# GpSimd adjacency conversion that builds the bf16 absence penalty (`convert`) in the masked-attention kernel

A Trainium2 kernel in raw Bass, reviewed for correctness before it was run.

## The reference

~~~python
import numpy as np
import jax
import jax.numpy as jnp
def _softmax(x, axis=-1):
    return jax.nn.softmax(x, axis=axis)
def _gelu(x):
    return jax.nn.gelu(x, approximate=True)
def _silu(x):
    return jax.nn.silu(x)
def _sigmoid(x):
    return jax.nn.sigmoid(x)
def _layernorm(x, axis=-1, eps=1e-05):
    m = jnp.mean(x, axis=axis, keepdims=True)
    v = jnp.var(x, axis=axis, keepdims=True)
    return (x - m) / jnp.sqrt(v + eps)
def _scatter_add(tgt, idx, src, axis=0):
    return tgt.at[idx].add(src)
def _segment_sum(src, seg, n):
    return jax.ops.segment_sum(src, seg, n)
kernel_name = 'mk_adj_preln_d1_adj_r2_42ec4a'
def setup_inputs(seed: int=0):
    np.random.seed(seed)
    _w = jnp.asarray
    def _rec_inputs():
        import jax
        import jax.numpy as jnp
        _gk = jax.random.key(seed)
        x = -0.001003 + 1 * jax.random.normal(jax.random.fold_in(_gk, 1), (6144, 128), jnp.float32)
        _a = jax.random.bernoulli(jax.random.fold_in(_gk, 2), 0.000651042, (6144, 6144))
        adj = _a.astype(jnp.int32)
        return (x, adj)
    x, adj = _rec_inputs()
    def _L0_gnn_setup():
        import jax, jax.numpy as jnp
        import numpy as np
        M = 6144
        N = 6144
        D = 128
        TEMPERATURE = 0.07
        NEG_PAD = jnp.float32(-2 ** 32 + 1)
        key = jax.random.key(seed)
        k1, k2, k3, k4 = jax.random.split(key, 4)
        xx_anchor = jax.random.normal(k1, (M, D), dtype=jnp.float32)
        inp = jax.random.normal(k2, (N, D), dtype=jnp.float32)
        adj = (jax.random.uniform(k3, (M, N)) < 0.002).astype(jnp.int32)
        limit = jnp.sqrt(6.0 / (D + D)).astype(jnp.float32)
        weight = jax.random.uniform(k4, (D, D), minval=-limit, maxval=limit, dtype=jnp.float32)
        return {'xx_anchor': xx_anchor, 'input': inp, 'adj': adj, 'weight': weight}
    _L0_gnn_all = _L0_gnn_setup()
    _L0_gnn_in = {k: v for k, v in _L0_gnn_all.items() if k in ('input', 'weight')}
    del _L0_gnn_all
    return {'x': x, 'adj': adj, 'L0_gnn_input': _L0_gnn_in['input'], 'L0_gnn_weight': _L0_gnn_in['weight']}
def reference(x, adj, L0_gnn_input, L0_gnn_weight):
    import jax
    import jax.numpy as jnp
    def _L0_gnn_ref(xx_anchor, input, adj, weight):
        import jax, jax.numpy as jnp
        import numpy as np
        M = 6144
        N = 6144
        D = 128
        TEMPERATURE = 0.07
        NEG_PAD = jnp.float32(-2 ** 32 + 1)
        anchor_adj = jnp.einsum('md,de,ne->mn', xx_anchor, weight, input)
        scores = jnp.where(adj > 0, anchor_adj, NEG_PAD)
        atten = jax.nn.softmax(scores / TEMPERATURE, axis=1)
        return atten @ input
    h = jnp.maximum(_layernorm(x, axis=-1), 0.0)
    x = x + _L0_gnn_ref(h, L0_gnn_input, adj, L0_gnn_weight)
    return x
_drawn_inputs = setup_inputs
def setup_inputs(seed=0):
    import zlib
    import numpy as np
    out = dict(_drawn_inputs(seed))
    spreads = {}
    factors = {}
    for name, (base, spread) in spreads.items():
        noise = np.random.default_rng([zlib.crc32(name.encode()), seed]).standard_normal(out[name].shape)
        drawn = base * np.exp(spread * noise) if base else spread * noise
        out[name] = jnp.asarray(drawn.astype(out[name].dtype))
    for name, factor in factors.items():
        out[name] = (out[name] * factor).astype(out[name].dtype)
    return out
~~~

## The kernel before

This version passed the check below.

~~~python
import concourse.bass as bass
from concourse import mybir
from contextlib import ExitStack
def gnn_masked_attention_kernel(
    nc: bass.Bass,
    x: bass.AP,
    adj: bass.AP,
    nodes: bass.AP,
    weight: bass.AP,
    out: bass.AP,
):
    fp32 = mybir.dt.float32
    bf16 = mybir.dt.bfloat16
    fp16 = mybir.dt.float16
    int32 = mybir.dt.int32
    ALU = mybir.AluOpType
    ACT = mybir.ActivationFunctionType
    AX = mybir.AxisListType
    M, D = x.shape
    N = nodes.shape[0]
    P = 128
    TILES = M // P
    BLOCKS = N // P
    TURN = 512
    TURNS = N // TURN
    PER_TURN = TURN // P
    SCORE = 1024
    SCORES = N // SCORE
    CONV = 2048
    CONVS = N // CONV
    PER_CONV = CONV // SCORE
    PER_EXP = SCORE // TURN
    PARTS = 4
    PART = BLOCKS // PARTS
    PART_TURNS = TURNS // PARTS
    EXPONENT = 0xFF << 23
    NODES_TOP = 14
    LEAST_FIELD = 16
    EPS = 1e-5
    H_SCALE = 2.0 ** 12
    Y_TOP = 14
    LEAST_Y_FIELD = 101
    ABSENT = 2.0 ** 64
    TEMPERATURE = 0.07
    LOWEST = -3.0e38
    BANKS = 3
    CYCLES = 3
    CYCLE = 4
    P_TURN = {0: 0, 1: 1, 4: 2, 5: 3, 8: 4, 9: 5}
    MULTIPLIED = (2, 3, 6, 7, 10, 11)
    S_AT = {2: (1, 4), 3: (1, 5), 6: (2, 0), 7: (2, 1), 10: (2, 2), 11: (2, 3)}
    P_AT = ((0, 3), (0, 5), (1, 1))
    D_AT = ((0, 4), (1, 0), (1, 2))
    D_HALVES = 6
    P_TURNS = 6
    SUMS = 9
    EARLY = 4
    HEAD = 3
    TAIL = 5
    LAST = TILES - 1
    adj_v = adj.rearrange("(t p) n -> t p n", p=P)
    x_v = x.rearrange("(t p) d -> t p d", p=P)
    out_v = out.rearrange("(t p) d -> t p d", p=P)
    nodes_v = nodes.rearrange("(b p) d -> p b d", p=P)
    ctx = ExitStack()
    with ctx:
        def sb(name, shape, dt):
            return ctx.enter_context(nc.sbuf_tensor(name, shape, dt))
        def pb(name, shape, dt):
            return ctx.enter_context(nc.psum_tensor(name, shape, dt))
        def sem(name):
            return ctx.enter_context(nc.semaphore(name))
        yT_hi = sb("yT_hi", [P, N], fp16)
        yT_lo = sb("yT_lo", [P, N], fp16)
        v = sb("v", [P, BLOCKS, 2, D], fp16)
        nodes_raw = sb("nodes_raw", [P, BLOCKS, D], fp32)
        probs = sb("probs", [P, 2, N], fp32)
        adj_i = sb("adj_i", [P, CONVS, CONV], int32)
        absent = sb("absent", [P, CONVS, CONV], bf16)
        pT_hi = sb("pT_hi", [P, BANKS, TURN], fp16)
        pT_lo = sb("pT_lo", [P, BANKS, TURN], fp16)
        split = sb("split", [P, BANKS, 2, TURN], fp16)
        pT_dma = sb("pT_dma", [P, D_HALVES, 2 * PER_TURN, P], fp16)
        hT_hi = sb("hT_hi", [P, 2, P], fp16)
        hT_lo = sb("hT_lo", [P, 2, P], fp16)
        h = sb("h", [P, 2, D], fp32)
        x_ln = sb("x_ln", [P, 2, D], fp32)
        x_res = sb("x_res", [P, 2, D], fp32)
        fin_a = sb("fin_a", [P, 2, D], fp32)
        fin = sb("fin", [P, 2, D], fp32)
        ident = sb("ident", [P, P], fp32)
        w = sb("w", [P, D], fp32)
        wT = sb("wT", [P, D], fp32)
        minus_half = sb("minus_half", [P, 1], fp32)
        stats = sb("stats", [P, 2, 6], fp32)
        mean_var = sb("mean_var", [P, 2, 2], fp32)
        var_eps = sb("var_eps", [P, 2, 1], fp32)
        rstd = sb("rstd", [P, 2, 1], fp32)
        chunk_max = sb("chunk_max", [P, 2, SCORES], fp32)
        row_max = sb("row_max", [P, 2, 1], fp32)
        neg_max = sb("neg_max", [P, 2, 1], fp32)
        chunk_sum = sb("chunk_sum", [P, 2, SUMS], fp32)
        row_sum = sb("row_sum", [P, 2, 1], fp32)
        recip = sb("recip", [P, 2, 1], fp32)
        inv_sum = sb("inv_sum", [P, 2, 1], fp32)
        part_max = sb("part_max", [P, PARTS], fp32)
        nodes_max = sb("nodes_max", [P, 1], fp32)
        nodes_top = sb("nodes_top", [P, 1], fp32)
        field = sb("field", [P, 1], int32)
        down = sb("down", [P, 1], int32)
        scale_bits = sb("scale_bits", [P, 1], int32)
        unscale_bits = sb("unscale_bits", [P, 1], int32)
        scale = scale_bits[:, :].bitcast(fp32)
        unscale = unscale_bits[:, :].bitcast(fp32)
        w_sum = sb("w_sum", [P, 1], fp32)
        w_top = sb("w_top", [P, 1], fp32)
        y_bound = sb("y_bound", [P, 1], fp32)
        y_field = sb("y_field", [P, 1], int32)
        y_down = sb("y_down", [P, 1], int32)
        y_scale_bits = sb("y_scale_bits", [P, 1], int32)
        y_unscale_bits = sb("y_unscale_bits", [P, 1], int32)
        y_scale = y_scale_bits[:, :].bitcast(fp32)
        y_unscale = y_unscale_bits[:, :].bitcast(fp32)
        exp_scale = sb("exp_scale", [P, 1], fp32)
        spread_w = sb("spread_w", [P, P], fp32)
        spread_nodes = sb("spread_nodes", [P, P], fp32)
        nodesT = probs[:, 1, :]
        ps_s = [pb(f"ps_s{i}", [P, SCORE], fp32) for i in range(2)]
        ps_t = [pb(f"ps_t{i}", [P, TURN], fp32) for i in range(BANKS)]
        ps_o = pb("ps_o", [P, 512], fp32)
        nodes_bank = [ps_s[i][:, TURN:2 * TURN] for i in range(2)]
        y_bank = ps_t + [ps_o]
        Y_BANKS = BANKS + 1
        top_areas = [ps_t[0][:, 0:P], ps_s[0][:, 2 * P:3 * P]]
        w_in = sem("w_in")
        nodes_in = [sem(f"nodes_in{i}") for i in range(PARTS)]
        x_ln_in = [sem(f"x_ln_in{i}") for i in range(2)]
        x_res_in = [sem(f"x_res_in{i}") for i in range(2)]
        adj_in = [sem(f"adj_in{i}") for i in range(CONVS)]
        stored = [sem(f"stored{i}") for i in range(2)]
        ident_zero = sem("ident_zero")
        ident_done = sem("ident_done")
        half_done = sem("half_done")
        present_done = sem("present_done")
        absent_done = sem("absent_done")
        stats_done = sem("stats_done")
        aggr_done = sem("aggr_done")
        var_done = sem("var_done")
        rstd_done = sem("rstd_done")
        h_done = sem("h_done")
        h_turned = sem("h_turned")
        hT_hi_done = sem("hT_hi_done")
        hT_lo_done = sem("hT_lo_done")
        turned = sem("turned")
        w_turned = sem("w_turned")
        wT_done = sem("wT_done")
        nodes_turned = sem("nodes_turned")
        nodesT_done = sem("nodesT_done")
        part_max_done = sem("part_max_done")
        nodes_max_done = sem("nodes_max_done")
        nodes_top_done = sem("nodes_top_done")
        w_sum_done = sem("w_sum_done")
        w_spread = sem("w_spread")
        w_sums_turned = sem("w_sums_turned")
        w_top_done = sem("w_top_done")
        nodes_spread = sem("nodes_spread")
        nodes_tops_turned = sem("nodes_tops_turned")
        y_bound_done = sem("y_bound_done")
        y_steps = sem("y_steps")
        scale_steps = sem("scale_steps")
        turn_freed = sem("turn_freed")
        y_made = sem("y_made")
        y_hi_done = sem("y_hi_done")
        y_lo_done = sem("y_lo_done")
        v_hi_done = sem("v_hi_done")
        v_lo_done = sem("v_lo_done")
        v_scaled = sem("v_scaled")
        v_last_done = sem("v_last_done")
        scores_made = sem("scores_made")
        masked = sem("masked")
        max_done = sem("max_done")
        neg_max_done = sem("neg_max_done")
        exp_done = sem("exp_done")
        exp_d_done = sem("exp_d_done")
        turned_in = [sem(f"turned_in{i}") for i in range(D_HALVES)]
        sp_waited = sem("sp_waited")
        hi_done = sem("hi_done")
        last_hi_done = sem("last_hi_done")
        pv_done = sem("pv_done")
        sum_done = sem("sum_done")
        recip_done = sem("recip_done")
        inv_done = sem("inv_done")
        fin_a_done = sem("fin_a_done")
        fin_done = sem("fin_done")
        pool_waited = sem("pool_waited")
        dve_waited = sem("dve_waited")
        def loads(u, s):
            return u * 8 + (16 - 8 * s)
        def evac(t, n, at=None):
            if at == LAST and n >= 8:
                n -= 2
            return t * TURNS + (n + 1 + EARLY)
        def high(t, n, at=None):
            return t * TURNS + (n - CYCLE + 3 + EARLY) if at == LAST and n >= 0 else evac(t, n)
        def has(at, ahead):
            return at is None or at + ahead < TILES
        def steps(eng, step):
            for t in range(HEAD):
                step(t, t % 2, t)
            with eng.Fori(HEAD, TILES - TAIL, 2) as i:
                step(i, 1, None)
                step(i + 1, 0, None)
            for t in range(TILES - TAIL, TILES):
                step(t, t % 2, t)
        block = ctx.enter_context(nc.Block())
        @block.sync
        def _(sp):
            def load_x(u, s):
                sp.dma_start(x_ln[:, s, :], x_v[u]).then_inc(x_ln_in[s], 16)
            def load_adj(u, c):
                sp.dma_start(adj_i[:, c, :], adj_v[u][:, c * CONV:(c + 1) * CONV]).then_inc(adj_in[c], 16)
            sp.dma_start(w[:, :], weight).then_inc(w_in, 16)
            for u in range(2):
                load_x(u, u)
            for i in range(1, PARTS, 2):
                blocks = slice(i * PART, (i + 1) * PART)
                sp.dma_start(nodes_raw[:, blocks, :], nodes_v[:, blocks, :]).then_inc(nodes_in[i], 16)
            sp.wait_ge(nodes_in[PARTS - 2], 16)
            for c in range(CONVS):
                load_adj(0, c)
            sp.dma_start(x_res[:, 0, :], x_v[0]).then_inc(x_res_in[0], 16)
            for u in range(2, 4):
                sp.wait_ge(h_done, u - 1)
                load_x(u, u % 2)
            def early_adj(n):
                sp.wait_ge(present_done, n + 1)
                load_adj(n // CONVS + 1, n % CONVS)
            for n in range(2 * CONVS - 1):
                early_adj(n)
            def turn_d(u, c, g, count):
                d = c + g
                sp.wait_ge(turn_freed, count)
                sp.sem_inc(sp_waited, 1)
                if not (isinstance(u, int) and u == 0):
                    sp.wait_ge(pv_done, u * TURNS + (2 * c + g + 1 - TURNS))
                sp.sem_inc(sp_waited, 1)
                sp.dma_start_transpose(pT_dma[:, d, :, :], split[:, d % BANKS, :, :].rearrange("p s n -> p (s n)"))\
                    .then_inc(turned_in[d], 16)
            for g in range(2):
                turn_d(0, 0, g, g + 1)
            early_adj(2 * CONVS - 1)
            def step(t, par, at):
                def next_adj(c):
                    if has(at, 3):
                        sp.wait_ge(present_done, t * CONVS + (2 * CONVS + c + 1))
                        load_adj(t + 3, c)
                for g in range(2):
                    turn_d(t, 2, g, evac(t, g - 2))
                next_adj(0)
                for g in range(2):
                    turn_d(t, 4, g, evac(t, 2 + g))
                next_adj(1)
                if has(at, 4):
                    sp.wait_ge(h_done, t + 3)
                    load_x(t + 4, par)
                if has(at, 1):
                    for g in range(2):
                        turn_d(t + 1, 0, g, evac(t, 6 + g))
                next_adj(2)
                if has(at, 1):
                    if at != 0:
                        sp.wait_ge(fin_done, t)
                    s = 1 - par
                    sp.dma_start(x_res[:, s, :], x_v[t + 1]).then_inc(x_res_in[s], 16)
            steps(sp, step)
        @block.gpsimd
        def _(pool):
            nc.gpsimd.memset(ident[:, :], 0.0).then_inc(ident_zero, 1)
            nc.gpsimd.memset(minus_half[:, :], -0.5).then_inc(half_done, 1)
            pool.wait_ge(ident_zero, 1)
            nc.gpsimd.affine_select(out=ident[:, :], in_=ident[:, :], compare_op=ALU.not_equal, fill=1.0,
                                    base=0, pattern=[[-1, P]], channel_multiplier=1).then_inc(ident_done, 1)
            pool.wait_ge(half_done, 1)
            def make_h(u, s, free):
                pool.wait_ge(aggr_done, u + 1)
                pool.sem_inc(pool_waited, 1)
                nc.gpsimd.tensor_scalar(var_eps[:, s, :], mean_var[:, s, 1:2], EPS, H_SCALE ** -2, ALU.add, ALU.mult)\
                    .then_inc(var_done, 1)
                pool.wait_ge(var_done, u + 1)
                nc.gpsimd.tensor_tensor(rstd[:, s, :], var_eps[:, s, :], minus_half[:, :], ALU.pow)\
                    .then_inc(rstd_done, 1)
                pool.wait_ge(rstd_done, u + 1)
                if free:
                    pool.wait_ge(h_turned, u - 1)
                pool.sem_inc(pool_waited, 1)
                nc.gpsimd.tensor_scalar(h[:, s, :], x_ln[:, s, :], mean_var[:, s, 0:1], rstd[:, s, :],
                                        ALU.subtract, ALU.mult).then_inc(h_done, 1)
            def convert(u, c, free):
                pool.wait_ge(adj_in[c], u * 16 + 16)
                if free:
                    pool.wait_ge(masked, u * SCORES + (PER_CONV * (c + 1) - SCORES))
                pool.sem_inc(pool_waited, 1)
                nc.gpsimd.tensor_scalar(absent[:, c, :], adj_i[:, c, :], 1.0, 0.0, ALU.min, ALU.max)\
                    .then_inc(present_done, 1)
                pool.wait_ge(present_done, u * CONVS + c + 1)
                pool.sem_inc(pool_waited, 1)
                nc.gpsimd.tensor_scalar(absent[:, c, :], absent[:, c, :], -ABSENT, ABSENT, ALU.mult, ALU.add)\
                    .then_inc(absent_done, 1)
            make_h(0, 0, False)
            make_h(1, 1, False)
            for c in range(CONVS):
                convert(0, c, False)
            make_h(2, 0, True)
            for c in range(CONVS):
                convert(1, c, True)
            convert(2, 0, True)
            blocks = slice((PARTS - 1) * PART, PARTS * PART)
            pool.wait_ge(scale_steps, 4)
            pool.wait_ge(v_hi_done, PARTS)
            nc.gpsimd.tensor_scalar(nodes_raw[:, blocks, :], nodes_raw[:, blocks, :], scale, 1.0, ALU.mult, ALU.mult)\
                .then_inc(v_scaled, 1)
            pool.wait_ge(v_scaled, 1)
            nc.gpsimd.tensor_tensor(v[:, blocks, 1, :], nodes_raw[:, blocks, :], v[:, blocks, 0, :], ALU.subtract)\
                .then_inc(v_last_done, 1)
            def step(t, par, at):
                if has(at, 2):
                    convert(t + 2, 1, True)
                    convert(t + 2, 2, True)
                if has(at, 3):
                    make_h(t + 3, 1 - par, True)
                    convert(t + 3, 0, True)
            steps(pool, step)
        @block.scalar
        def _(act):
            def hi_h(u, s):
                act.wait_ge(h_turned, u + 1)
                if not (isinstance(u, int) and u < 2):
                    act.wait_ge(scores_made, u * SCORES - SCORES)
                nc.scalar.activation(hT_hi[:, s, :], ps_s[s if isinstance(u, int) and u < 2 else 0][:, 0:P],
                                     ACT.Relu).then_inc(hT_hi_done, 1)
            def exp_p(u, s, c):
                act.wait_ge(neg_max_done, u + 1)
                part = probs[:, s, c * SCORE:(c + 1) * SCORE]
                nc.scalar.activation(part, part, ACT.Exp, bias=neg_max[:, s, :], scale=exp_scale[:, :],
                                     accum_out=chunk_sum[:, s, c // 2:c // 2 + 1]).then_inc(exp_done, 1)
            def exp_d(u, s, c, g, n, free):
                d = c + g
                col = (2 * c + g) * TURN
                act.wait_ge(neg_max_done, u + 1)
                if free is not None:
                    act.wait_ge(turn_freed, free)
                nc.scalar.activation(ps_t[n % BANKS][:, :], probs[:, s, col:col + TURN], ACT.Exp,
                                     bias=neg_max[:, s, :], scale=exp_scale[:, :],
                                     accum_out=chunk_sum[:, s, 3 + d:4 + d]).then_inc(exp_d_done, 1)
            def hi_d(u, c, g, n):
                d = c + g
                act.wait_ge(exp_d_done, u * D_HALVES + (d + 1))
                if d >= BANKS:
                    act.wait_ge(turned_in[d - BANKS], u * 16 + 16)
                elif not (isinstance(u, int) and u == 0):
                    act.wait_ge(turned_in[d + BANKS], u * 16)
                nc.scalar.activation(split[:, d % BANKS, 0, :], ps_t[n % BANKS][:, :], ACT.Copy)\
                    .then_inc(hi_done, 1)
            def v_hi(i):
                if i == 0:
                    act.wait_ge(scale_steps, 4)
                blocks = slice(i * PART, (i + 1) * PART)
                nc.scalar.activation(v[:, blocks, 0, :], nodes_raw[:, blocks, :], ACT.Copy, scale=scale)\
                    .then_inc(v_hi_done, 1)
            def hi_p(t, k, at):
                if at == LAST:
                    return
                p = P_TURN[k]
                act.wait_ge(turned, t * P_TURNS + (p + 1))
                if p >= BANKS:
                    act.wait_ge(pv_done, t * TURNS + (MULTIPLIED[p - BANKS] + 1))
                elif at != 0:
                    act.wait_ge(pv_done, t * TURNS + (MULTIPLIED[p + BANKS] + 1 - TURNS))
                nc.scalar.activation(pT_hi[:, p % BANKS, :], ps_t[k % BANKS][:, :], ACT.Copy).then_inc(hi_done, 1)
            for i in range(0, PARTS, 2):
                blocks = slice(i * PART, (i + 1) * PART)
                act.dma_start(nodes_raw[:, blocks, :], nodes_v[:, blocks, :]).then_inc(nodes_in[i], 16)
            for k in range(TURNS):
                act.wait_ge(nodes_turned, k + 1)
                nc.scalar.activation(nodesT[:, k * TURN:(k + 1) * TURN], nodes_bank[k % 2], ACT.Copy)\
                    .then_inc(nodesT_done, 1)
                if k == 2 * PART_TURNS - 1:
                    for u in range(2):
                        hi_h(u, u)
            act.wait_ge(y_steps, 3)
            for k in range(TURNS):
                act.wait_ge(y_made, k + 1)
                nc.scalar.activation(yT_hi[:, k * TURN:(k + 1) * TURN], y_bank[k % Y_BANKS][:, :], ACT.Copy,
                                     scale=y_scale).then_inc(y_hi_done, 1)
                if k >= 5 and k % 2 == 1:
                    v_hi((k - 5) // 2)
            for g in range(2):
                exp_d(0, 0, 0, g, g - 4, None)
            for g in range(2):
                hi_d(0, 0, g, g - 4)
            exp_p(0, 0, 1)
            for g in range(2):
                exp_d(0, 0, 2, g, g - 2, 1 if g else None)
            for g in range(2):
                hi_d(0, 2, g, g - 2)
            def step(t, par, at):
                nxt = 1 - par
                for z in range(CYCLES):
                    hi_p(t, CYCLE * z, at)
                    ahead, c = P_AT[z]
                    if has(at, ahead):
                        exp_p(t + ahead, (par + ahead) % 2, c)
                    hi_p(t, CYCLE * z + 1, at)
                    if z == 0 and at != 0:
                        act.wait_ge(fin_done, t)
                        act.dma_start(out_v[t - 1], fin[:, nxt, :]).then_inc(stored[nxt], 16)
                    ahead, c = D_AT[z]
                    if has(at, ahead):
                        s = (par + ahead) % 2
                        for g in range(2):
                            n = CYCLE * z + 2 + g
                            exp_d(t + ahead, s, c, g, n, evac(t, n - BANKS))
                        if z == 0 and has(at, 2):
                            hi_h(t + 2, par)
                        for g in range(2):
                            hi_d(t + ahead, c, g, CYCLE * z + 2 + g)
                    elif z == 0 and has(at, 2):
                        hi_h(t + 2, par)
            steps(act, step)
            act.wait_ge(fin_done, TILES)
            last = (TILES - 1) % 2
            act.dma_start(out_v[TILES - 1], fin[:, last, :]).then_inc(stored[last], 16)
            for s in range(2):
                act.wait_ge(stored[s], 16 * (TILES // 2))
        @block.vector
        def _(dve):
            def x_stats(u, s):
                dve.wait_ge(x_ln_in[s], loads(u, s))
                nc.vector.bn_stats(stats[:, s, :], x_ln[:, s, :]).then_inc(stats_done, 1)
                dve.wait_ge(stats_done, u + 1)
                dve.sem_inc(dve_waited, 1)
                nc.vector.bn_aggr(mean_var[:, s, :], stats[:, s, :]).then_inc(aggr_done, 1)
            def lo_h(u, s, area):
                dve.wait_ge(hT_hi_done, u + 1)
                nc.vector.scalar_tensor_tensor(out=hT_lo[:, s, :], in0=area[:, 0:P], scalar=0.0,
                                               in1=hT_hi[:, s, :], op0=ALU.max, op1=ALU.subtract)\
                    .then_inc(hT_lo_done, 1)
            def mask(u, s, j):
                dve.wait_ge(absent_done, u * CONVS + (j // PER_CONV + 1))
                dve.wait_ge(scores_made, u * SCORES + (j + 1))
                dve.sem_inc(dve_waited, 1)
                c, part = j // PER_CONV, j % PER_CONV
                nc.vector.tensor_tensor_reduce(
                    out=probs[:, s, j * SCORE:(j + 1) * SCORE],
                    in0=ps_s[j % 2][:, :], in1=absent[:, c, part * SCORE:(part + 1) * SCORE],
                    scale=1.0, scalar=LOWEST, op0=ALU.subtract, op1=ALU.max,
                    accum_out=chunk_max[:, s, j:j + 1]).then_inc(masked, 1)
            def find_max(u, s):
                dve.wait_ge(masked, u * SCORES + SCORES)
                nc.vector.tensor_reduce(row_max[:, s, :], chunk_max[:, s, :], AX.X, ALU.max).then_inc(max_done, 1)
                dve.wait_ge(max_done, u + 1)
                nc.vector.tensor_scalar(neg_max[:, s, :], row_max[:, s, :], exp_scale[:, :], -1.0, ALU.mult, ALU.mult)\
                    .then_inc(neg_max_done, 1)
            def lo_p(t, k, at):
                n, p = k, P_TURN[k]
                if at == LAST:
                    dve.wait_ge(turned, t * P_TURNS + (p + 1))
                    dve.wait_ge(pv_done, t * TURNS + (MULTIPLIED[p - BANKS] + 1 - (0 if p >= BANKS else TURNS)))
                    nc.vector.tensor_copy(pT_hi[:, p % BANKS, :], ps_t[n % BANKS][:, :]).then_inc(last_hi_done, 1)
                    dve.wait_ge(last_hi_done, p + 1)
                else:
                    dve.wait_ge(hi_done, evac(t, n, at))
                nc.vector.tensor_tensor(pT_lo[:, p % BANKS, :], ps_t[n % BANKS][:, :], pT_hi[:, p % BANKS, :],
                                        ALU.subtract).then_inc(turn_freed, 1)
            def lo_d(c, g, n, count):
                d = c + g
                dve.wait_ge(hi_done, count)
                nc.vector.tensor_tensor(split[:, d % BANKS, 1, :], ps_t[n % BANKS][:, :], split[:, d % BANKS, 0, :],
                                        ALU.subtract).then_inc(turn_freed, 1)
            def invert_sum(u, s):
                dve.wait_ge(exp_done, u * 3 + 3)
                dve.wait_ge(exp_d_done, u * D_HALVES + D_HALVES)
                nc.vector.reduce_sum(row_sum[:, s, :], chunk_sum[:, s, :], AX.X).then_inc(sum_done, 1)
                dve.wait_ge(sum_done, u + 1)
                nc.vector.reciprocal(recip[:, s, :], row_sum[:, s, :]).then_inc(recip_done, 1)
                dve.wait_ge(recip_done, u + 1)
                nc.vector.tensor_scalar(inv_sum[:, s, :], recip[:, s, :], unscale, None, ALU.mult)\
                    .then_inc(inv_done, 1)
            def finish(u, s, free):
                dve.wait_ge(inv_done, u + 1)
                dve.wait_ge(x_res_in[s], loads(u, s))
                dve.wait_ge(pv_done, u * TURNS + TURNS)
                nc.vector.scalar_tensor_tensor(out=fin_a[:, s, :], in0=ps_o[:, 0:D], scalar=inv_sum[:, s, :],
                                               in1=x_res[:, s, :], op0=ALU.mult, op1=ALU.add)\
                    .then_inc(fin_a_done, 1)
                dve.wait_ge(fin_a_done, u + 1)
                if free:
                    dve.wait_ge(stored[s], loads(u - 2, s))
                nc.vector.scalar_tensor_tensor(out=fin[:, s, :], in0=ps_o[:, D:2 * D], scalar=inv_sum[:, s, :],
                                               in1=fin_a[:, s, :], op0=ALU.mult, op1=ALU.add)\
                    .then_inc(fin_done, 1)
            def y_lo(k):
                dve.wait_ge(y_hi_done, k + 1)
                cols = slice(k * TURN, (k + 1) * TURN)
                nc.vector.scalar_tensor_tensor(out=yT_lo[:, cols], in0=y_bank[k % Y_BANKS][:, :], scalar=y_scale,
                                               in1=yT_hi[:, cols], op0=ALU.mult, op1=ALU.subtract)\
                    .then_inc(y_lo_done, 1)
            def v_lo(i):
                dve.wait_ge(v_hi_done, i + 1)
                dve.wait_ge(scale_steps, 4)
                blocks = slice(i * PART, (i + 1) * PART)
                nc.vector.scalar_tensor_tensor(out=v[:, blocks, 1, :], in0=nodes_raw[:, blocks, :], scalar=scale,
                                               in1=v[:, blocks, 0, :], op0=ALU.mult, op1=ALU.subtract)\
                    .then_inc(v_lo_done, 1)
            def y_scales():
                dve.wait_ge(w_top_done, 1)
                dve.wait_ge(nodes_top_done, 1)
                nc.vector.tensor_tensor(y_bound[:, :], nodes_top[:, :], w_top[:, :], ALU.mult)\
                    .then_inc(y_bound_done, 1)
                dve.wait_ge(y_bound_done, 1)
                nc.vector.tensor_scalar(y_field[:, :], y_bound[:, :].bitcast(int32), EXPONENT, None,
                                        ALU.bitwise_and).then_inc(y_steps, 1)
                dve.wait_ge(y_steps, 1)
                nc.vector.tensor_scalar(y_down[:, :], y_field[:, :], float(LEAST_Y_FIELD << 23),
                                        float((2 * 127 + Y_TOP) << 23), ALU.max, ALU.subtract).then_inc(y_steps, 1)
                dve.wait_ge(y_steps, 2)
                nc.vector.tensor_scalar(y_scale_bits[:, :], y_down[:, :], -1.0, None, ALU.mult).then_inc(y_steps, 1)
                nc.vector.tensor_scalar(y_unscale_bits[:, :], y_field[:, :], float(LEAST_Y_FIELD << 23),
                                        float(Y_TOP << 23), ALU.max, ALU.subtract).then_inc(y_steps, 1)
                dve.wait_ge(y_steps, 4)
                nc.vector.tensor_scalar(exp_scale[:, :], y_unscale, 1.0 / (H_SCALE * TEMPERATURE), None, ALU.mult)\
                    .then_inc(y_steps, 1)
            def nodes_scale():
                nc.vector.tensor_scalar(field[:, :], nodes_top[:, :].bitcast(int32), EXPONENT, None,
                                        ALU.bitwise_and).then_inc(scale_steps, 1)
                dve.wait_ge(scale_steps, 1)
                nc.vector.tensor_scalar(down[:, :], field[:, :], float(LEAST_FIELD << 23),
                                        float((2 * 127 + NODES_TOP) << 23), ALU.max, ALU.subtract)\
                    .then_inc(scale_steps, 1)
                nc.vector.tensor_scalar(unscale_bits[:, :], field[:, :], float(LEAST_FIELD << 23),
                                        float(NODES_TOP << 23), ALU.max, ALU.subtract).then_inc(scale_steps, 1)
                dve.wait_ge(scale_steps, 3)
                nc.vector.tensor_scalar(scale_bits[:, :], down[:, :], -1.0, None, ALU.mult)\
                    .then_inc(scale_steps, 1)
            def find_part_max(i):
                dve.wait_ge(nodes_in[i], 16)
                nc.vector.tensor_reduce(part_max[:, i:i + 1], nodes_raw[:, i * PART:(i + 1) * PART, :], AX.XY,
                                        ALU.max, apply_absolute_value=True).then_inc(part_max_done, 1)
            dve.wait_ge(w_in, 16)
            nc.vector.tensor_reduce(w_sum[:, :], w[:, :], AX.X, ALU.add, apply_absolute_value=True)\
                .then_inc(w_sum_done, 1)
            dve.wait_ge(ident_done, 1)
            dve.wait_ge(w_sum_done, 1)
            nc.vector.tensor_scalar(spread_w[:, :], ident[:, :], 0.0, w_sum[:, :], ALU.mult, ALU.add)\
                .then_inc(w_spread, 1)
            dve.wait_ge(w_turned, 1)
            nc.vector.tensor_copy(wT[:, :], ps_o[:, 0:D]).then_inc(wT_done, 1)
            x_stats(0, 0)
            x_stats(1, 1)
            dve.wait_ge(w_sums_turned, 1)
            nc.vector.tensor_reduce(w_top[:, :], top_areas[0], AX.X, ALU.max).then_inc(w_top_done, 1)
            for i in range(PARTS):
                find_part_max(i)
                if i == 2:
                    for u in range(2):
                        lo_h(u, u, ps_s[u])
            dve.wait_ge(part_max_done, PARTS)
            nc.vector.reduce_max(nodes_max[:, :], part_max[:, :], AX.X).then_inc(nodes_max_done, 1)
            dve.wait_ge(nodes_max_done, 1)
            nc.vector.tensor_scalar(spread_nodes[:, :], ident[:, :], 0.0, nodes_max[:, :], ALU.mult, ALU.add)\
                .then_inc(nodes_spread, 1)
            dve.wait_ge(nodes_tops_turned, 1)
            nc.vector.tensor_reduce(nodes_top[:, :], top_areas[1], AX.X, ALU.max).then_inc(nodes_top_done, 1)
            y_scales()
            for k in range(TURNS):
                y_lo(k)
                if k == 1:
                    nodes_scale()
                if k == 7:
                    x_stats(2, 0)
                if k >= 5 and k % 2 == 1:
                    mask(0, 0, (k - 5) // 2)
            mask(0, 0, SCORES - 2)
            mask(0, 0, SCORES - 1)
            find_max(0, 0)
            for j in range(2):
                mask(1, 1, j)
            for g in range(2):
                lo_d(0, g, g - 4, g + 1)
            mask(1, 1, 2)
            v_lo(0)
            mask(1, 1, 3)
            def step(t, par, at):
                nxt = 1 - par
                if at != 0:
                    finish(t - 1, nxt, at is None or at > 2)
                for z in range(CYCLES):
                    ahead, c = ((0, 2), (0, 4), (1, 0))[z]
                    if has(at, ahead):
                        for g in range(2):
                            n = CYCLE * z - 2 + g
                            lo_d(c, g, n, high(t, n, at))
                    lo_p(t, CYCLE * z, at)
                    for q in range(2):
                        ahead, j = S_AT[CYCLE * z + 2 + q]
                        if has(at, ahead):
                            mask(t + ahead, (par + ahead) % 2, j)
                            if j == SCORES - 1:
                                if has(at, 2):
                                    lo_h(t + 2, par, ps_s[0])
                                find_max(t + ahead, (par + ahead) % 2)
                        if q == 0:
                            lo_p(t, CYCLE * z + 1, at)
                            if z == 1 and has(at, 3):
                                x_stats(t + 3, nxt)
                            if z == 2:
                                invert_sum(t, par)
                            if at == 0 and z < 2:
                                v_lo(1 + z)
            steps(dve, step)
            finish(TILES - 1, (TILES - 1) % 2, True)
        @block.tensor
        def _(pe):
            def turn_h(u, s, area):
                pe.wait_ge(h_done, u + 1)
                nc.tensor.transpose(area[:, 0:P], h[:, s, :], ident[:, :]).then_inc(h_turned, 1)
            def score(s, j, i):
                part, y, q = ((hT_hi, yT_hi, 0), (hT_hi, yT_lo, 0), (hT_hi, yT_hi, 1), (hT_hi, yT_lo, 1),
                              (hT_lo, yT_hi, 0), (hT_lo, yT_hi, 1))[i]
                cols = slice(j * SCORE + q * 512, j * SCORE + (q + 1) * 512)
                made = nc.tensor.matmul(ps_s[j % 2][:, q * 512:(q + 1) * 512], part[:, s, :], y[:, cols],
                                        start=(part is hT_hi and y is yT_hi), stop=(part is hT_lo))
                if i == 5:
                    made.then_inc(scores_made, 1)
            def scores_ready(u, j):
                if not (isinstance(u, int) and u == 0 and j < 2):
                    pe.wait_ge(masked, u * SCORES + (j - 1))
            def turn(t, par, k, at):
                if k % 2 == 0:
                    pe.wait_ge(exp_done, t * 3 + (P_TURN[k] // 2 + 1))
                pe.wait_ge(turn_freed, evac(t, 5 if at == TILES - 1 and k == 9 else k - BANKS))
                for b in range(PER_TURN):
                    col = (k + 2) * TURN + b * P
                    made = nc.tensor.transpose(ps_t[k % BANKS][:, b * P:(b + 1) * P], probs[:, par, col:col + P],
                                               ident[:, :])
                made.then_inc(turned, 1)
            def product(t, par, k, at):
                if at == 0 and k % PART_TURNS == 0:
                    if k // PART_TURNS == PARTS - 1:
                        pe.wait_ge(v_last_done, 1)
                    else:
                        pe.wait_ge(v_lo_done, k // PART_TURNS + 1)
                if k in MULTIPLIED:
                    p = MULTIPLIED.index(k)
                    pe.wait_ge(turn_freed, evac(t, k - 2, at))
                    hi = [pT_hi[:, p % BANKS, b * P:(b + 1) * P] for b in range(PER_TURN)]
                    lo = [pT_lo[:, p % BANKS, b * P:(b + 1) * P] for b in range(PER_TURN)]
                else:
                    d = k // CYCLE * 2 + k % 2
                    pe.wait_ge(turned_in[d], t * 16 + 16)
                    hi = [pT_dma[:, d, b, :] for b in range(PER_TURN)]
                    lo = [pT_dma[:, d, PER_TURN + b, :] for b in range(PER_TURN)]
                area = ps_o
                for b in range(PER_TURN):
                    blk = k * PER_TURN + b
                    nc.tensor.matmul(area[:, 0:2 * D], hi[b], v[:, blk, :, :].rearrange("p s d -> p (s d)"),
                                     start=(blk == 0), stop=(blk == BLOCKS - 1), skip_group_check=True)
                    made = nc.tensor.matmul(area[:, 0:D], lo[b], v[:, blk, 0, :],
                                            start=False, stop=(blk == BLOCKS - 1), skip_group_check=True)
                made.then_inc(pv_done, 1)
            pe.wait_ge(ident_done, 1)
            pe.wait_ge(w_in, 16)
            nc.tensor.transpose(ps_o[:, 0:D], w[:, :], ident[:, :]).then_inc(w_turned, 1)
            pe.wait_ge(w_spread, 1)
            nc.tensor.transpose(top_areas[0], spread_w[:, :], ident[:, :]).then_inc(w_sums_turned, 1)
            def make_y(k):
                pe.wait_ge(nodesT_done, k + 1)
                if k == 0:
                    pe.wait_ge(wT_done, 1)
                    pe.wait_ge(w_top_done, 1)
                if k >= Y_BANKS:
                    pe.wait_ge(y_lo_done, k - Y_BANKS + 1)
                nc.tensor.matmul(y_bank[k % Y_BANKS][:, :], wT[:, :], nodesT[:, k * TURN:(k + 1) * TURN],
                                 start=True, stop=True).then_inc(y_made, 1)
            for k in range(TURNS):
                if k % PART_TURNS == 0:
                    pe.wait_ge(nodes_in[k // PART_TURNS], 16)
                if k >= 2:
                    pe.wait_ge(nodesT_done, k - 1)
                for b in range(PER_TURN):
                    made = nc.tensor.transpose(nodes_bank[k % 2][:, b * P:(b + 1) * P],
                                               nodes_raw[:, k * PER_TURN + b, :], ident[:, :])
                made.then_inc(nodes_turned, 1)
                if k == 2 * PART_TURNS - 1:
                    for u in range(2):
                        turn_h(u, u, ps_s[u])
                if k in (PART_TURNS - 1, 2 * PART_TURNS - 1):
                    make_y(k // PART_TURNS)
            pe.wait_ge(hT_lo_done, 2)
            pe.wait_ge(nodes_spread, 1)
            nc.tensor.transpose(top_areas[1], spread_nodes[:, :], ident[:, :]).then_inc(nodes_tops_turned, 1)
            for k in range(2, Y_BANKS):
                make_y(k)
            pe.wait_ge(nodesT_done, TURNS)
            def first_scores(j):
                pe.wait_ge(y_lo_done, 2 * (j + 1))
                scores_ready(0, j)
                for i in range(6):
                    score(0, j, i)
            for k in range(Y_BANKS, TURNS):
                make_y(k)
                if k % 2 == 1:
                    first_scores((k - 5) // 2)
            for j in range(SCORES - 2, SCORES):
                first_scores(j)
            for j in range(4):
                scores_ready(1, j)
                for i in range(6):
                    score(1, j, i)
            def scores(t, par, k, at):
                ahead, j = S_AT[k]
                if has(at, ahead):
                    scores_ready(t + ahead, j)
                    if j == 0:
                        pe.wait_ge(hT_lo_done, t + 3)
                    for i in range(6):
                        score((par + ahead) % 2, j, i)
            def step(t, par, at):
                for z in range(CYCLES):
                    k = CYCLE * z
                    turn(t, par, k, at)
                    scores(t, par, k + 2, at)
                    turn(t, par, k + 1, at)
                    if z == 0 and at != 0:
                        pe.wait_ge(fin_done, t)
                    for q in range(2):
                        product(t, par, k + q, at)
                    scores(t, par, k + 3, at)
                    if z == 0 and has(at, 2):
                        pe.wait_ge(masked, t * SCORES + (SCORES + 5))
                        turn_h(t + 2, par, ps_s[0])
                    for q in range(2, CYCLE):
                        product(t, par, k + q, at)
            steps(pe, step)
_INS = ["x", "adj", "L0_gnn_input", "L0_gnn_weight"]
def kernel(**inputs):
    import numpy as _np
    import concourse.bacc as _bacc
    from concourse import mybir as _mybir
    from concourse.bass_utils import run_bass_kernel_spmd as _run
    nc = _bacc.Bacc("TRN2", target_bir_lowering=False, num_devices=1)
    arrays, args = {}, []
    for name in _INS:
        a = _np.ascontiguousarray(inputs[name])
        arrays[f"in_{name}_dram"] = a
        args.append(nc.dram_tensor(f"in_{name}_dram", a.shape, _mybir.dt.from_np(a.dtype), kind="ExternalInput").ap())
    shape = inputs["x"].shape
    args.append(nc.dram_tensor("out_0_dram", shape, _mybir.dt.float32, kind="ExternalOutput").ap())
    gnn_masked_attention_kernel(nc, *args)
    r = _run(nc, [arrays], core_ids=[0])
    return r.results[0]["out_0_dram"]
~~~

## The change

`convert` turns a 2048-column chunk of the int32 adjacency matrix into a bf16 penalty that the Vector engine subtracts from the scores. The change has the GpSimd pass over `adj_i` compare each entry with zero and scale the result by `ABSENT`, in place of clamping it to 0 or 1. Semaphores, buffers and instruction count stay as they were, so the three-tile adjacency prefetch and the score pipeline keep their schedule.

~~~diff
--- before.py
+++ after.py
@@ -299,9 +299,9 @@
                 pool.wait_ge(adj_in[c], u * 16 + 16)
                 if free:
                     pool.wait_ge(masked, u * SCORES + (PER_CONV * (c + 1) - SCORES))
                 pool.sem_inc(pool_waited, 1)
-                nc.gpsimd.tensor_scalar(absent[:, c, :], adj_i[:, c, :], 1.0, 0.0, ALU.min, ALU.max)\
+                nc.gpsimd.tensor_scalar(absent[:, c, :], adj_i[:, c, :], 0.0, ABSENT, ALU.is_le, ALU.mult)\
                     .then_inc(present_done, 1)
                 pool.wait_ge(present_done, u * CONVS + c + 1)
                 pool.sem_inc(pool_waited, 1)
                 nc.gpsimd.tensor_scalar(absent[:, c, :], absent[:, c, :], -ABSENT, ABSENT, ALU.mult, ALU.add)\
~~~

## The check

The check is the build for the chip, then a run in the instruction-level simulator with its race detector on. The run must end, and the outputs must be finite and agree with the reference within bounds. The ways it can end:

A. it passes
B. a data race: two accesses to the same memory (SBUF, PSUM or DRAM) that nothing orders, a PSUM bank conflict among them
C. a semaphore race: a wait that different increments can meet, or an increment or clear that is not ordered with a wait and can change what the wait sees
D. deadlock or hang: instructions wait on each other for ever, whether the build finds the cycle, the simulator stops, or the run times out
E. NaN or inf turns up in an output or on the way
F. wrong values: finite, but they differ from the reference by more than the check allows
G. a read of memory that was never written or still holds another tile's data, or an access out of bounds
H. the build refuses the kernel: no space, an operand or instruction that the hardware rules do not allow, or a check of the builder such as low-precision accumulation
I. the chip stops the program with an error

## The review, before the run

The only edit is the first of the two GpSimd instructions in `convert`. The question is whether its new output still suits every reader of `absent`.

**Ordering and semaphores: unchanged.**
- The first instruction still reads `adj_i[:, c, :]` after `adj_in[c]` reaches `u * 16 + 16`. It writes `absent` after the `masked` wait and increments `present_done` once.
- SP still reloads `adj_i` only after `present_done`. The new instruction is still the last reader of that chunk.
- The second instruction still waits for `present_done` at `u * CONVS + c + 1`, which orders its in-place read after the first write. It increments `absent_done` once per chunk.
- `mask` still waits for `absent_done` at `u * CONVS + (j // PER_CONV + 1)`. Three chunks per tile match `CONVS = 3`, so no count or trip moves.

No new race, semaphore ambiguity or deadlock follows.

**Shapes, dtypes and build.** Operands are the same: int32 SBUF input, bf16 SBUF output, two immediates, no PSUM operand on GpSimd. `ALU.is_le` is the one op not used elsewhere in the file. The kernel already uses `ALU.not_equal` in `affine_select`, so a comparison is not exotic here. Some refusal risk remains, but it is small. `2.0 ** 64` is exact in bf16 and fp32.

**Numerics: the place of least trust.** Before the change, the first pass gave present = 1 or 0, and the second computed `present * -ABSENT + ABSENT`. That is 0 for an edge and 2^64 for a non-edge.

After the change, `(adj <= 0) * ABSENT` already gives the finished penalty: 2^64 for a non-edge and 0 for an edge. The second pass is still there:

`nc.gpsimd.tensor_scalar(absent[:, c, :], absent[:, c, :], -ABSENT, ABSENT, ALU.mult, ALU.add)`

- Edge, adj = 1: 0 · (−2^64) + 2^64 = 2^64.
- Non-edge, adj = 0: 2^64 · (−2^64) = −2^128. The largest finite fp32 is just under 2^128, so the product is −inf, and adding 2^64 leaves −inf. A wider intermediate would not help, because bf16 has the same exponent range and −2^128 does not fit.

The sense is therefore inverted and the non-edge value overflows. An adjacency row averages about 4 edges in 6144 columns, so every row is almost entirely −inf.

**Downstream, trip by trip.**
1. `mask` uses `op0=ALU.subtract`, so a non-edge becomes score − (−inf) = +inf in `probs`. `op1=ALU.max` puts +inf in every `chunk_max`.
2. `find_max` gives `row_max` = +inf. `exp_scale` is finite and positive, about 2^-9 / 286.7 ≈ 7e-6, so `neg_max` = −inf.
3. `exp_p` and `exp_d` evaluate Exp(inf · scale + (−inf)). The argument is NaN, and the ScalarE activation page of the Trainium skill says Exp maps NaN to NaN.
4. `chunk_sum`, `row_sum`, `recip` and `inv_sum` become NaN. So do `split`, `pT_hi` and the PV accumulators in `ps_o`. `finish` writes NaN to every row of `out`.

The infinity first appears in `absent` at tile 0, chunk 0, and no later instruction clamps it.

**Could it end as finite wrong values?** Only if the bf16 store saturated to about −3.39e38. Then non-edges would hold a huge positive score and win the softmax, giving roughly a mean over non-neighbours. Even there, rounding of `row_max * exp_scale` could leave a huge residue in the Exp argument. An ordinary fp32 overflow gives inf, so this is the minor alternative.

**Checked and safe.**
- `absent` is fully written before it is read, with no stale or out-of-range access.
- PSUM banks, transposes and DMA buffers are not touched by the edit.
- The old power-of-two penalty trick for rows without edges is sound, but the new values never reach it.

The new first pass would be correct alone, but the conversion after it is applied a second time.

Chances: A 1%, B 1%, C 0.5%, D 0.5%, E 88%, F 6%, G 0.5%, H 2%, I 0.5%.

Forecast: E.

## The result

The version produced NaN or inf.

~~~text
NonfiniteError: absent has 131004 nonfinite elements, 99.9481201171875%
~~~

## Why

**The fault.** `convert` makes the penalty in two GpSimd instructions, and the change made the first one do the whole job while the second stayed.

The old first instruction used `1.0, 0.0, ALU.min, ALU.max`. It turned an adjacency entry into a present flag of 0 or 1. The second instruction expects exactly that flag:

`nc.gpsimd.tensor_scalar(absent[:, c, :], absent[:, c, :], -ABSENT, ABSENT, ALU.mult, ALU.add)`

It gives 2^64 for a flag of 0 and 0 for a flag of 1.

The new first instruction uses `0.0, ABSENT, ALU.is_le, ALU.mult`. For adj = 0 the comparison gives 1 and the product is 2^64. For adj = 1 it gives 0. That is already the finished penalty, and the second instruction then transforms it again:

- Non-edge: 2^64 · (−2^64) = −2^128. The largest finite fp32 lies just below 2^128 and bf16 has the same exponent range, so the result is −inf, and adding 2^64 leaves it there.
- Edge: 0 · (−2^64) + 2^64 = 2^64, which is finite.

So every non-edge is nonfinite and every edge is finite and wrong.

**The message.** 131004 elements at 99.9481201171875% is a view of 131072 elements, with 68 finite ones. 131072 is 128 × 1024. That is the size of the slice `mask` takes as `in1=absent[:, c, part * SCORE:(part + 1) * SCORE]`, while `convert` writes 128 × 2048. The count therefore fits a check made when the Vector engine reads the first bad slice; this is an inference from the size.

At an edge probability of 0.000651042, 131072 entries hold about 85 edges. 68 is within two standard deviations of that, so the finite elements fit the edges. A store that saturated to a finite value would not have produced this message.

**What has nothing to do with it.** The waits on `adj_in`, `masked`, `present_done` and `absent_done` and their counts are unchanged.

**The repair.** No separate repair is shown. Restoring `1.0, 0.0, ALU.min, ALU.max` in the first instruction gives back the earlier version, which passed the check. That cures the cause: the second instruction again receives 0 or 1.

The other way keeps the new first instruction, deletes the second together with the wait and `sem_inc` before it, and makes `mask` wait on `present_done` with the same count (not run). `present_done` and `absent_done` each rise once per chunk, so the numbers carry over. Lowering `ABSENT` until the product fits would only silence the nonfinite check, because edges would still receive the penalty and non-edges would still be favoured (not run).

**Not settled.** The message does not name the tile, chunk or instruction, nor say whether the elements are −inf or NaN. The run stopped at `absent`, so the later course through `probs`, `neg_max`, Exp and `out` is reasoning and was not run.

## On a chip

It would very probably do harm on a chip too, because the fault is arithmetic: the GPSIMD page of the Trainium skill says the ordinary elementwise path computes in fp32, where −2^128 does not fit. Even if the overflow saturated, the code would subtract a huge negative number at non-edges and 2^64 at edges, so the mask would be inverted. No chip run is shown.

## The review in hindsight

The review was right in letter and cause. The deciding step was to carry both values of adj through both instructions, not only the edited one: "Non-edge, adj = 0: 2^64 · (−2^64) = −2^128."

It also weighed the two escapes with reasons. It noted that a wider intermediate would not help a bf16 output, and it kept saturation as the minor alternative under F. It named `absent` as the place where the infinity first appears, and the tool's message names that tensor.

Its four downstream steps to NaN in `out` were not needed for the verdict, and the run did not reach them. There is no real flaw in the argument.

## What to carry to other kernels

When a change alters what one instruction of a multi-step conversion produces, carry every possible input value through all the steps that follow, in particular any step that rewrites the same buffer in place. Two steps that each make sense alone can apply the same transformation twice. With large sentinel constants, check the product of two of them against the exponent range: 2^64 times 2^64 already overflows fp32 and bf16. When a nonfinite message gives a count and a percentage, the implied view size helps to identify the access that was checked.
